# A change to a kernel

A Trainium2 kernel in Tile for eight cores. Each change is traced through the code before it is run; then its result is given, and at the end why.

## The reference

~~~python
import numpy as np
import jax
import jax.numpy as jnp
def _softmax(x, axis=-1):
    return jax.nn.softmax(x, axis=axis)
def _gelu(x):
    return jax.nn.gelu(x, approximate=True)
def _silu(x):
    return jax.nn.silu(x)
def _sigmoid(x):
    return jax.nn.sigmoid(x)
def _layernorm(x, axis=-1, eps=1e-05):
    m = jnp.mean(x, axis=axis, keepdims=True)
    v = jnp.var(x, axis=axis, keepdims=True)
    return (x - m) / jnp.sqrt(v + eps)
def _scatter_add(tgt, idx, src, axis=0):
    return tgt.at[idx].add(src)
def _segment_sum(src, seg, n):
    return jax.ops.segment_sum(src, seg, n)
kernel_name = 'mk_flamingo_gated_d1_seqx_r4_825e32'
def setup_float32(seed: int=0):
    np.random.seed(seed)
    _w = jnp.asarray
    def _rec_inputs():
        import jax
        import jax.numpy as jnp
        _rk = jax.random.key(0)
        x = 7.22e-05 + 1 * jax.random.normal(jax.random.fold_in(_rk, 1), (4, 512, 512), jnp.float32)
        _lenS = 512 - jax.random.randint(jax.random.fold_in(_rk, 7), (4,), 0, max(1, 512 // 4) + 1, jnp.int32)
        _lenS2 = 512 - jax.random.randint(jax.random.fold_in(_rk, 8), (4,), 0, max(1, 512 // 4) + 1, jnp.int32)
        _ctx_1024P = jax.random.normal(jax.random.fold_in(_rk, 11), (4, 16, 256), jnp.float32)
        _ctx_1024c = jax.random.dirichlet(jax.random.fold_in(_rk, 511), 0.3 * jnp.ones((16,), jnp.float32), (4, 512))
        _ctx_1024t = jnp.einsum('bsk,bkd->bsd', _ctx_1024c, _ctx_1024P)
        _ctx_1024t = _ctx_1024t * jax.lax.rsqrt(jnp.mean(jnp.square(_ctx_1024t)) + 1e-12) * 0.953939
        ctx_1024 = 2.81802e-05 + 1.00001 * (_ctx_1024t + 0.3 * jax.random.normal(jax.random.fold_in(_rk, 611), (4, 512, 256), jnp.float32))
        _g = jax.random.normal(jax.random.fold_in(_rk, 9001), (2, 1), jnp.float32)
        _g = jnp.sign(_g) * jnp.maximum(jnp.abs(_g), 1.0) + (_g == 0) * 1.0
        g_xattn = _g[0]
        g_ffn = _g[1]
        return (x, ctx_1024, g_xattn, g_ffn)
    x, ctx_1024, g_xattn, g_ffn = _rec_inputs()
    def _L0_xattn_setup():
        import jax, jax.numpy as jnp
        import numpy as np
        key = jax.random.key(0)
        ks = jax.random.split(key, 6)
        B, L, N, C, D = (8, 128, 512, 256, 128)
        return {'teacher_logits': jax.random.normal(ks[0], (B, L, N), dtype=jnp.float32), 'teacher_features': jax.random.normal(ks[1], (B, N, C), dtype=jnp.float32), 'Wq': jax.random.normal(ks[2], (D, C), dtype=jnp.float32) * (1.0 / np.sqrt(C)), 'bq': jnp.zeros((D,), dtype=jnp.float32), 'Wk': jax.random.normal(ks[3], (D, C), dtype=jnp.float32) * (1.0 / np.sqrt(C)), 'bk': jnp.zeros((D,), dtype=jnp.float32)}
    _L0_xattn_all = _L0_xattn_setup()
    _L0_xattn_in = {k: v for k, v in _L0_xattn_all.items() if k in ('Wq', 'bq', 'Wk', 'bk')}
    del _L0_xattn_all
    def _L0_ffn_setup():
        import jax, jax.numpy as jnp
        import numpy as np
        D_MODEL = 512
        D_EXPERT = 2048
        EPS = 1e-08
        def ternary_quant(w):
            scale = jnp.mean(jnp.abs(w)) + EPS
            q = jnp.clip(jnp.round(w / scale), -1.0, 1.0) * scale
            return w + jax.lax.stop_gradient(q - w)
        key = jax.random.key(0)
        k_x, k_up, k_gate, k_down = jax.random.split(key, 4)
        std_in = 1.0 / np.sqrt(D_MODEL)
        std_exp = 1.0 / np.sqrt(D_EXPERT)
        return {'x': jax.random.normal(k_x, (4, 512, D_MODEL), dtype=jnp.float32), 'W_up': jax.random.normal(k_up, (D_EXPERT, D_MODEL), dtype=jnp.float32) * std_in, 'W_gate': jax.random.normal(k_gate, (D_EXPERT, D_MODEL), dtype=jnp.float32) * std_in, 'W_down': jax.random.normal(k_down, (D_MODEL, D_EXPERT), dtype=jnp.float32) * std_exp}
    _L0_ffn_all = _L0_ffn_setup()
    _L0_ffn_in = {k: v for k, v in _L0_ffn_all.items() if k in ('W_up', 'W_gate', 'W_down')}
    del _L0_ffn_all
    return {'x': x, 'ctx_1024': ctx_1024, 'g_xattn': g_xattn, 'g_ffn': g_ffn, 'L0_xattn_Wq': _L0_xattn_in['Wq'], 'L0_xattn_bq': _L0_xattn_in['bq'], 'L0_xattn_Wk': _L0_xattn_in['Wk'], 'L0_xattn_bk': _L0_xattn_in['bk'], 'L0_ffn_W_up': _L0_ffn_in['W_up'], 'L0_ffn_W_gate': _L0_ffn_in['W_gate'], 'L0_ffn_W_down': _L0_ffn_in['W_down']}
def reference_float32(x, ctx_1024, g_xattn, g_ffn, L0_xattn_Wq, L0_xattn_bq, L0_xattn_Wk, L0_xattn_bk, L0_ffn_W_up, L0_ffn_W_gate, L0_ffn_W_down):
    import jax
    import jax.numpy as jnp
    def _L0_xattn_ref(teacher_logits, teacher_features, Wq, bq, Wk, bk):
        import jax, jax.numpy as jnp
        import numpy as np
        query = jnp.einsum('bnc,dc->bnd', teacher_features, Wq) + bq
        key = jnp.einsum('bnc,dc->bnd', teacher_features, Wk) + bk
        energy = jnp.einsum('bnd,bmd->bnm', query, key)
        attention = jax.nn.softmax(energy, axis=-1)
        x_m = jnp.einsum('bln,bmn->blm', teacher_logits, attention)
        return x_m
    def _L0_ffn_ref(x, W_up, W_gate, W_down):
        import jax, jax.numpy as jnp
        import numpy as np
        D_MODEL = 512
        D_EXPERT = 2048
        EPS = 1e-08
        def ternary_quant(w):
            scale = jnp.mean(jnp.abs(w)) + EPS
            q = jnp.clip(jnp.round(w / scale), -1.0, 1.0) * scale
            return w + jax.lax.stop_gradient(q - w)
        wu = ternary_quant(W_up)
        wg = ternary_quant(W_gate)
        wd = ternary_quant(W_down)
        up = jnp.einsum('bsd,ed->bse', x, wu)
        gate = jnp.einsum('bsd,ed->bse', x, wg)
        hidden = jax.nn.silu(up) * gate
        return jnp.einsum('bse,de->bsd', hidden, wd)
    x = x + jnp.tanh(g_xattn[0]) * _L0_xattn_ref(_layernorm(x, axis=-1), ctx_1024, L0_xattn_Wq, L0_xattn_bq, L0_xattn_Wk, L0_xattn_bk)
    x = x + jnp.tanh(g_ffn[0]) * _L0_ffn_ref(_layernorm(x, axis=-1), L0_ffn_W_up, L0_ffn_W_gate, L0_ffn_W_down)
    return x
_drawn_inputs = setup_float32
def setup_float32(seed=0):
    import zlib
    import numpy as np
    out = dict(_drawn_inputs(seed))
    spreads = {'L0_xattn_bq': (0.0, 0.1), 'L0_xattn_bk': (0.0, 0.1)}
    factors = {}
    for name, (base, spread) in spreads.items():
        noise = np.random.default_rng([zlib.crc32(name.encode()), seed]).standard_normal(out[name].shape)
        drawn = base * np.exp(spread * noise) if base else spread * noise
        out[name] = jnp.asarray(drawn.astype(out[name].dtype))
    for name, factor in factors.items():
        out[name] = (out[name] * factor).astype(out[name].dtype)
    return out
def setup_inputs():
    return {k: jnp.asarray(v).astype(jnp.bfloat16) for k, v in setup_float32(0).items()}
def reference(**inputs):
    out = reference_float32(**{k: v.astype(jnp.float32) for k, v in inputs.items()})
    return jax.tree.map(lambda v: v.astype(jnp.bfloat16), out)
~~~

## The kernel

This version passes the check below.

~~~python
import concourse.bass as bass
import concourse.tile as tile
from concourse import mybir
from concourse.libnrt import PhysicalAddress, get_dma_mask_from_physical, logical_to_physical_core_id
F32 = mybir.dt.float32
BF16 = mybir.dt.bfloat16
U16 = mybir.dt.uint16
ALU = mybir.AluOpType
ACT = mybir.ActivationFunctionType
AX = mybir.AxisListType
ET = mybir.EngineType
G8 = [list(range(8))]
NW = 2048 * 512
def input_shard_spec():
    b = ("core_a", "core_b")
    e = ("core_a", "core_b", "hbm")
    return {
        "x": (b, "hbm", None),
        "ctx_1024": (b, None, None),
        "L0_ffn_W_up": (e, None),
        "L0_ffn_W_gate": (e, None),
        "L0_ffn_W_down": (None, e),
    }
def kernel(tc, ins, outs):
    with (
        tc.sbuf_pool(name="sb", bufs=1) as sb,
        tc.psum_pool(name="ps", bufs=1) as pp,
        tc.manual_schedule(engines={ET.PE, ET.Activation, ET.DVE, ET.Pool, ET.SP}),
    ):
        _body(tc, ins, outs, sb, pp)
def _body(tc, ins, outs, sb, pp):
    nc = tc.nc
    V, S, PE = nc.vector, nc.scalar, nc.tensor
    out = outs[0][:, :, :].flatten_outer_dims()
    x_in = ins["x"][:, :, :].flatten_outer_dims()
    ctx_in = ins["ctx_1024"][:, :, :].flatten_outer_dims()
    def T(shape, dt, name):
        return sb.tile(shape, dt, name=name)
    def PB(k, shape, dt=F32):
        return pp.tile(shape, dt, name=f"bank{k}", tag=f"bank{k}")
    wraw = T([128, 3, 1024], BF16, "wraw")
    xs = T([128, 2, 512], BF16, "xs")
    cs = T([128, 4, 256], BF16, "cs")
    wqk = T([128, 2, 256], BF16, "wqk")
    bqk = T([128, 2], BF16, "bqk")
    gg = T([128, 2], BF16, "gg")
    nc.sync.dma_start(out=cs[:], in_=ctx_in.rearrange("(t p) c -> p t c", p=128))
    nc.sync.dma_start(out=wqk[:, 1], in_=ins["L0_xattn_Wk"][:, :])
    nc.sync.dma_start(out=wqk[:, 0], in_=ins["L0_xattn_Wq"][:, :])
    nc.sync.dma_start(out=wraw[:, 0].rearrange("p (j d) -> p j d", j=2), in_=ins["L0_ffn_W_up"][:, :].rearrange("(j p) d -> p j d", p=128))
    nc.sync.dma_start(out=bqk[:, 0:1], in_=ins["L0_xattn_bq"][:].unsqueeze(1))
    nc.sync.dma_start(out=bqk[:, 1:2], in_=ins["L0_xattn_bk"][:].unsqueeze(1))
    nc.sync.dma_start(out=xs[:], in_=x_in.rearrange("(t p) d -> p t d", p=128))
    nc.sync.dma_start(out=wraw[:, 1].rearrange("p (j d) -> p j d", j=2), in_=ins["L0_ffn_W_gate"][:, :].rearrange("(j p) d -> p j d", p=128))
    nc.sync.dma_start(out=gg[:, 0:1], in_=ins["g_xattn"][:].unsqueeze(0).to_broadcast([128, 1]))
    nc.sync.dma_start(out=gg[:, 1:2], in_=ins["g_ffn"][:].unsqueeze(0).to_broadcast([128, 1]))
    nc.sync.dma_start(out=wraw[:, 2].rearrange("p (t e) -> p t e", t=4), in_=ins["L0_ffn_W_down"][:, :].rearrange("(t p) e -> p t e", p=128))
    S.preload_act_table_set("natural_log_exp_and_others")
    stat_all = T([128, 8, 2], F32, "stat_all")
    stat_d = T([128, 8, 2], F32, "stat_d")
    w_all = [[T([128, 8, 4, 128], BF16, f"w_all{m}{j}") for j in range(2)] for m in range(2)]
    wd_all = [T([128, 8, 512], BF16, f"wd_all{j}") for j in range(2)]
    o_all = [T([128, 8, 256], BF16, f"o_all{k}") for k in range(4)]
    zw = T([128, 128], BF16, "zw")
    nc.vector.memset(zw[:], 0.0)
    with tc.collective(
        replica_groups=G8,
        shared_outs=[stat_all[:], stat_d[:]] + [w_all[m][j][:] for m in range(2) for j in range(2)] + [t[:] for t in wd_all] + [t[:] for t in o_all],
        sems=12,
    ) as cc:
        def bcast(k, dst, src, pat="R p f -> S p R f"):
            n = cc.remote_dma_broadcast_einops(dst, src, remote_sem=cc.sems[k], repeat=pat)
            cc.wait_inc(cc.sems[k], n, acquire=[dst])
        ident = T([128, 128], BF16, "ident")
        V.memset(ident[:], 1.0)
        nc.gpsimd.affine_select(out=ident[:], in_=ident[:], compare_op=ALU.is_equal, fill=0.0, base=0, pattern=[[-1, 128]], channel_multiplier=1)
        onesb = T([128, 128], BF16, "onesb")
        V.memset(onesb[:], 1.0)
        invd = T([128, 128], BF16, "invd")
        V.memset(invd[:], 1.0 / 512)
        ones = T([128, 128], F32, "ones")
        V.memset(ones[:], 1.0)
        pst = T([128, 4], F32, "pst")
        V.memset(pst[:], 0.0)
        c192 = T([128, 1], F32, "c192")
        V.memset(c192[:], 192.0)
        eps = T([128, 1], F32, "eps")
        V.memset(eps[:], 1e-5)
        wmp = PB(1, [128, 128])
        def warm(n, o=wmp[:]):
            for _ in range(n):
                PE.matmul(o, zw[:], zw[:], start=True, stop=True)
        warm(23)
        cT = T([128, 2, 512], BF16, "cT")
        pc = [PB(3, [128, 512], BF16), PB(4, [128, 512], BF16)]
        for c in range(2):
            for t in range(4):
                PE.transpose(pc[c][:, t * 128:(t + 1) * 128], cs[:, t, c * 128:(c + 1) * 128], ident[:])
        wqkT = T([128, 2, 2, 128], BF16, "wqkT")
        pw = [PB(2, [128, 2, 128], BF16), PB(7, [128, 2, 128], BF16)]
        for m in (1, 0):
            for c in range(2):
                PE.transpose(pw[m][:, c], wqk[:, m, c * 128:(c + 1) * 128], ident[:])
        S.copy(cT[:, 0], pc[0][:])
        V.tensor_copy(cT[:, 1], pc[1][:])
        S.copy(wqkT[:, 1], pw[1][:])
        V.tensor_copy(wqkT[:, 0], pw[0][:])
        bqf = T([128, 2], F32, "bqf")
        V.tensor_copy(bqf[:], bqk[:])
        tg = T([128, 2], F32, "tg")
        warm(6)
        B = [5, 6, 3, 4]
        qkT = T([128, 2, 512], BF16, "qkT")
        pq = [[PB(B[2 - 2 * m + n], [128, 256]) for n in range(2)] for m in range(2)]
        for m in (1, 0):
            for n in range(2):
                for c in range(2):
                    PE.matmul(pq[m][n][:], wqkT[:, m, c], cT[:, c, n * 256:(n + 1) * 256], start=(c == 0), stop=(c == 1))
        wabs = T([128, 3, 1024], U16, "wabs")
        wTp = [None] * 3
        def w_abs(m):
            V.tensor_scalar(out=wabs[:, m], in0=wraw[:, m].bitcast(U16), scalar1=0x7FFF, scalar2=None, op0=ALU.bitwise_and)
        def w_transpose(m, bank):
            wTp[m] = PB(bank, [128, 1024], BF16)
            for j in range(2):
                for t in range(4):
                    if m < 2:
                        src = wraw[:, m].rearrange("p (j d) -> p j d", j=2)[:, j, t * 128:(t + 1) * 128]
                    else:
                        src = wraw[:, 2].rearrange("p (t e) -> p t e", t=4)[:, t, j * 128:(j + 1) * 128]
                    PE.transpose(wTp[m][:, (j * 4 + t) * 128:(j * 4 + t + 1) * 128], src, ident[:])
        def w_sum(m):
            for k in range(8):
                PE.matmul(misc[:, m:m + 1], wabs[:, m, k * 128:(k + 1) * 128].bitcast(BF16), onesb[:, 0:1], start=(k == 0), stop=(k == 7))
        pxt = PB(2, [128, 4, 256], BF16)
        for t in range(2):
            for j in range(4):
                PE.transpose(pxt[:, j, t * 128:(t + 1) * 128], xs[:, t, j * 128:(j + 1) * 128], ident[:])
        w_abs(0)
        for m in (1, 0):
            S.activation(out=qkT[:, m, 0:256], in_=pq[m][0][:], func=ACT.Identity, bias=bqf[:, m:m + 1])
            V.tensor_scalar(out=qkT[:, m, 256:512], in0=pq[m][1][:], scalar1=bqf[:, m:m + 1], scalar2=None, op0=ALU.add)
        misc = PB(7, [128, 512])
        w_sum(0)
        S.activation(out=tg[:], in_=gg[:], func=ACT.Exp, scale=2.0)
        xT = T([128, 4, 256], BF16, "xT")
        S.copy(xT[:], pxt[:])
        w_abs(1)
        V.tensor_scalar(out=tg[:], in0=tg[:], scalar1=1.0, scalar2=None, op0=ALU.add)
        V.reciprocal(tg[:], tg[:])
        V.tensor_scalar(out=tg[:], in0=tg[:], scalar1=-2.0, scalar2=1.0, op0=ALU.mult, op1=ALU.add)
        warm(7)
        P = T([128, 4, 512], BF16, "P")
        PT = T([128, 4, 512], BF16, "PT")
        nmx = T([128, 4], F32, "nmx")
        Z = T([128, 4], F32, "Z")
        dc = T([128, 4], F32, "dc")
        dcb = T([128, 4], BF16, "dcb")
        D = T([128, 4, 128], BF16, "D")
        pe = [None] * 4
        def energy(i):
            pe[i] = PB(B[i], [128, 512])
            PE.matmul(pe[i][:], qkT[:, 0, i * 128:(i + 1) * 128], qkT[:, 1], start=True, stop=True)
        def rowmax(i):
            V.tensor_reduce(out=nmx[:, i:i + 1], in_=pe[i][:], axis=AX.X, op=ALU.max, negate=True)
        def expo(i):
            S.activation(out=P[:, i], in_=pe[i][:], func=ACT.Exp, bias=nmx[:, i:i + 1], accum_out=Z[:, i:i + 1])
        def recip(i):
            V.reciprocal(dc[:, i:i + 1], Z[:, i:i + 1])
        def diag(i):
            V.tensor_scalar(out=D[:, i], in0=ident[:], scalar1=dc[:, i:i + 1], scalar2=tg[:, 0:1], op0=ALU.mult, op1=ALU.mult)
            nc.gpsimd.tensor_scalar(out=dcb[:, i:i + 1], in0=dc[:, i:i + 1], scalar1=tg[:, 0:1], scalar2=1.0 / 512, op0=ALU.mult, op1=ALU.mult)
        def ptrans(i, pt):
            for j in range(4):
                PE.matmul(pt[:, j], P[:, i, j * 128:(j + 1) * 128], D[:, i], start=True, stop=True)
        def pcol(i):
            for j in range(4):
                PE.matmul(misc[:, 64 + j * 4 + i:65 + j * 4 + i], P[:, i, j * 128:(j + 1) * 128], dcb[:, i:i + 1], start=True, stop=True)
        def pevac(i, pt, eng):
            if eng is V:
                V.tensor_copy(PT[:, :, i * 128:(i + 1) * 128], pt[:])
            else:
                S.copy(PT[:, :, i * 128:(i + 1) * 128], pt[:])
        scl = T([128, 4], F32, "scl")
        inv = T([128, 4], F32, "inv")
        qa = [T([128, 512], BF16, f"qa{k}") for k in range(6)]
        qw = [T([128, 512], BF16, f"qw{k}") for k in range(6)]
        def q_round(m, j, eng):
            k = m * 2 + j
            src = wTp[m][:, j * 512:(j + 1) * 512]
            if eng is V:
                V.tensor_scalar(out=qa[k][:], in0=src, scalar1=inv[:, m:m + 1], scalar2=192.0, op0=ALU.mult, op1=ALU.add)
            else:
                S.activation(out=qa[k][:], in_=src, func=ACT.Identity, scale=inv[:, m:m + 1], bias=c192[:])
        def q_clip(m, j):
            k = m * 2 + j
            V.tensor_scalar(out=qa[k][:], in0=qa[k][:], scalar1=193.0, scalar2=191.0, op0=ALU.min, op1=ALU.max)
        def q_send(m, j):
            k = m * 2 + j
            V.tensor_scalar(out=qw[k][:], in0=qa[k][:], scalar1=192.0, scalar2=None, op0=ALU.subtract)
            dst = wd_all[j][:] if m == 2 else w_all[m][j][:].rearrange("p r t e -> p r (t e)")
            bcast(2 + k, dst, qw[k][:])
        def pt_bank(i):
            return PB(B[i], [128, 4, 128])
        energy(0)
        energy(1)
        w_sum(1)
        energy(2)
        energy(3)
        w_transpose(0, 0)
        w_transpose(1, 1)
        rowmax(0)
        V.tensor_copy(pst[:, 0:2], misc[:, 0:2])
        bcast(0, stat_all[:], pst[:, 0:2])
        for i in range(1, 4):
            rowmax(i)
        for i in range(4):
            expo(i)
        gram = PB(2, [128, 2, 128])
        for t in range(2):
            for j in range(4):
                c = xT[:, j, t * 128:(t + 1) * 128]
                PE.matmul(gram[:, t], c, c, start=(j == 0), stop=(j == 3))
        PE.matmul(misc[:, 8:24], ones[:], stat_all[:].rearrange("p r f -> p (r f)"), start=True, stop=True)
        for t in range(2):
            for j in range(4):
                PE.matmul(misc[:, 128 + t:129 + t], xT[:, j, t * 128:(t + 1) * 128], invd[:, 0:1], start=(j == 0), stop=(j == 3))
        pts = [pt_bank(0)]
        warm(8, pts[0][:, 0])
        mx = T([128, 2], F32, "mx")
        mxb = T([128, 2], BF16, "mxb")
        xx = T([128, 128], F32, "xx")
        ssq = T([128, 2], F32, "ssq")
        var = T([128, 2], F32, "var")
        lv = T([128, 2], F32, "lv")
        sd = T([128, 2], F32, "sd")
        R1 = T([128, 2], F32, "R1")
        e2 = T([128, 2], F32, "e2")
        ml = T([128, 2], F32, "ml")
        Ds = T([128, 2, 128], BF16, "Ds")
        De = T([128, 2, 128], BF16, "De")
        V.tensor_reduce(out=scl[:, 0:2], in_=misc[:, 8:24].rearrange("p (r f) -> p f r", r=8), axis=AX.X, op=ALU.add)
        recip(0)
        V.tensor_scalar(out=scl[:, 0:2], in0=scl[:, 0:2], scalar1=1.0 / NW, scalar2=1e-8, op0=ALU.mult, op1=ALU.add)
        diag(0)
        V.reciprocal(inv[:, 0:2], scl[:, 0:2])
        recip(1)
        ptrans(0, pts[0])
        V.tensor_copy(mx[:], misc[:, 128:130])
        q_round(0, 0, V)
        diag(1)
        q_clip(0, 0)
        recip(2)
        q_send(0, 0)
        pts.append(pt_bank(1))
        warm(6, pts[1][:, 0])
        ptrans(1, pts[1])
        diag(2)
        for t in range(2):
            V.tensor_tensor_reduce(out=xx[:], in0=gram[:, t], in1=ident[:], scale=1.0, scalar=0.0, op0=ALU.mult, op1=ALU.add, accum_out=ssq[:, t:t + 1])
        pts.append(pt_bank(2))
        warm(6, pts[2][:, 0])
        ptrans(2, pts[2])
        V.tensor_tensor(out=var[:], in0=mx[:], in1=mx[:], op=ALU.mult)
        recip(3)
        V.scalar_tensor_tensor(out=var[:], in0=ssq[:], scalar=1.0 / 512, in1=var[:], op0=ALU.mult, op1=ALU.subtract)
        diag(3)
        V.tensor_copy(mxb[:], mx[:])
        pevac(0, pts[0], S)
        pevac(1, pts[1], S)
        S.activation(out=lv[:], in_=var[:], func=ACT.Ln, bias=eps[:])
        S.activation(out=sd[:], in_=lv[:], func=ACT.Exp, scale=0.5)
        pevac(2, pts[2], V)
        x2T = [None] * 4
        def xmix(i):
            x2T[i] = PB(B[i], [128, 256])
            for j in range(4):
                PE.matmul(x2T[i][:], PT[:, j, i * 128:(i + 1) * 128], xT[:, j], start=(j == 0), stop=False)
        def xadd(i):
            for t in range(2):
                PE.matmul(x2T[i][:, t * 128:(t + 1) * 128], xs[:, t, i * 128:(i + 1) * 128], Ds[:, t], start=False, stop=(t == 1))
        xmix(0)
        pts.append(pt_bank(3))
        ptrans(3, pts[3])
        pevac(3, pts[3], S)
        for i in range(4):
            pcol(i)
        for t in range(2):
            V.tensor_scalar(out=Ds[:, t], in0=ident[:], scalar1=sd[:, t:t + 1], scalar2=None, op0=ALU.mult)
        abb = T([128, 4], BF16, "abb")
        with nc.allow_low_precision("bf16 like the probabilities themselves"):
            V.tensor_reduce(out=abb[:], in_=misc[:, 64:80].rearrange("p (j i) -> p j i", i=4), axis=AX.X, op=ALU.add)
        q_round(1, 0, V)
        V.tensor_scalar(out=e2[:], in0=var[:], scalar1=1e-5, scalar2=1e-5, op0=ALU.add, op1=ALU.mult)
        q_clip(1, 0)
        w_abs(2)
        q_send(1, 0)
        q_round(0, 1, V)
        xmix(1)
        pM = misc[:, 256:512]
        for j in range(4):
            PE.matmul(pM, abb[:, j:j + 1].to_broadcast([128, 128]), xT[:, j], start=(j == 0), stop=False)
        for t in range(2):
            PE.matmul(pM[:, t * 128:(t + 1) * 128], mxb[:, t:t + 1].to_broadcast([128, 128]), Ds[:, t], start=False, stop=(t == 1))
        mean = T([128, 256], F32, "mean")
        S.copy(mean[:], pM)
        xadd(0)
        xadd(1)
        xmix(2)
        xadd(2)
        xmix(3)
        xadd(3)
        w_sum(2)
        hT = T([128, 4, 256], BF16, "hT")
        sq = T([128, 4, 256], BF16, "sq")
        for i in range(4):
            V.tensor_tensor(out=hT[:, i], in0=x2T[i][:], in1=mean[:], op=ALU.subtract)
            S.activation(out=sq[:, i], in_=hT[:, i], func=ACT.Square)
        S.activation(out=R1[:], in_=lv[:], func=ACT.Exp, scale=-0.5)
        for t in range(2):
            V.tensor_scalar(out=De[:, t], in0=ident[:], scalar1=e2[:, t:t + 1], scalar2=None, op0=ALU.mult)
        V.tensor_copy(pst[:, 2:3], misc[:, 2:3])
        bcast(1, stat_d[:], pst[:, 2:4])
        V.tensor_scalar(out=ml[:], in0=mx[:], scalar1=tg[:, 0:1], scalar2=None, op0=ALU.mult)
        q_clip(0, 1)
        q_round(1, 1, V)
        q_send(0, 1)
        q_clip(1, 1)
        q_send(1, 1)
        def proj(m, j, r2, bank):
            b = PB(bank, [128, 2, 256])
            for u in range(2):
                for t in range(4):
                    PE.matmul(b[:, u], w_all[m][j][:, r2 * 2 + u, t], hT[:, t], start=(t == 0), stop=(t == 3))
            return b
        ups = [PB(2, [128, 2, 256]), PB(B[0], [128, 2, 256])]
        for u in range(2):
            for t in range(4):
                for r2 in range(2):
                    PE.matmul(ups[r2][:, u], w_all[0][0][:, r2 * 2 + u, t], hT[:, t], start=(t == 0), stop=(t == 3))
        pv = PB(7, [128, 512])
        for j in range(4):
            PE.matmul(pv[:, 0:256], invd[:], sq[:, j], start=(j == 0), stop=False)
        for t in range(2):
            PE.matmul(pv[:, t * 128:(t + 1) * 128], onesb[:], De[:, t], start=False, stop=(t == 1))
        for t in range(2):
            for j in range(4):
                PE.matmul(pv[:, 256 + t:257 + t], sq[:, j, t * 128:(t + 1) * 128], invd[:, 0:1], start=(j == 0), stop=False)
            PE.matmul(pv[:, 256 + t:257 + t], De[:, t], onesb[:, 0:1], start=False, stop=True)
            for j in range(4):
                PE.matmul(pv[:, 258 + t:259 + t], xT[:, j, t * 128:(t + 1) * 128], abb[:, j:j + 1], start=(j == 0), stop=(j == 3))
        Rx = T([128, 258], F32, "Rx")
        R = Rx[:, 0:256]
        Rl = Rx[:, 256:258]
        S.activation(out=Rx[:], in_=pv[:, 0:258], func=ACT.Ln)
        S.activation(out=Rx[:], in_=Rx[:], func=ACT.Exp, scale=-0.5)
        S.preload_act_table_set("silu_and_others")
        V.tensor_tensor(out=ml[:], in0=pv[:, 258:260], in1=ml[:], op=ALU.subtract)
        V.tensor_tensor(out=ml[:], in0=ml[:], in1=R1[:], op=ALU.mult)
        V.tensor_tensor(out=ml[:], in0=ml[:], in1=mx[:], op=ALU.add)
        hid = T([128, 2, 8, 256], BF16, "hid")
        def flat(a):
            return a.rearrange("p a b -> p (a b)")
        def upscale(pu):
            su = sb.tile([128, 2, 256], F32, name="su", tag="su", bufs=3)
            V.tensor_tensor(out=su[:], in0=pu[:], in1=R.unsqueeze(1).to_broadcast([128, 2, 256]), op=ALU.mult)
            sl = sb.tile([128, 512], F32, name="sl", tag="sl", bufs=4)
            S.activation(out=sl[:], in_=flat(su[:]), func=ACT.Silu, scale=scl[:, 0:1])
            return sl
        def gated(j, r2, sl, pg):
            V.tensor_tensor(out=flat(hid[:, j, r2 * 2:r2 * 2 + 2]), in0=sl[:], in1=flat(pg[:]), op=ALU.mult)
        ups.append(proj(0, 0, 2, B[1]))
        ups.append(proj(0, 0, 3, B[2]))
        w_transpose(2, 0)
        sls = [upscale(u) for u in ups[:3]]
        gs = [proj(1, 0, 0, B[3])]
        gated(0, 0, sls[0], gs[0])
        sls.append(upscale(ups[3]))
        gs.append(proj(1, 0, 1, 1))
        gated(0, 1, sls[1], gs[1])
        gs.append(proj(1, 0, 2, 2))
        gated(0, 2, sls[2], gs[2])
        PE.matmul(pv[:, 272:288], ones[:], stat_d[:].rearrange("p r f -> p (r f)"), start=True, stop=True)
        V.tensor_reduce(out=scl[:, 2:3], in_=pv[:, 272:288].rearrange("p (r f) -> p f r", r=8)[:, 0:1], axis=AX.X, op=ALU.add)
        V.tensor_scalar(out=scl[:, 2:3], in0=scl[:, 2:3], scalar1=1.0 / NW, scalar2=1e-8, op0=ALU.mult, op1=ALU.add)
        V.reciprocal(inv[:, 2:3], scl[:, 2:3])
        for j in range(2):
            q_round(2, j, V)
            q_clip(2, j)
            q_send(2, j)
        gs.append(proj(1, 0, 3, B[0]))
        gated(0, 3, sls[3], gs[3])
        cf = T([128, 2], F32, "cf")
        V.tensor_scalar(out=cf[:], in0=Rl, scalar1=scl[:, 1:2], scalar2=scl[:, 2:3], op0=ALU.mult, op1=ALU.mult)
        V.tensor_scalar(out=cf[:], in0=cf[:], scalar1=tg[:, 1:2], scalar2=None, op0=ALU.mult)
        pu = proj(0, 1, 0, B[1])
        sl = upscale(pu)
        pg = proj(1, 1, 0, B[2])
        gated(1, 0, sl, pg)
        x2 = T([128, 2, 512], F32, "x2")
        ph = PB(7, [128, 2, 512], BF16)
        for t in range(2):
            for i in range(4):
                PE.transpose(ph[:, t, i * 128:(i + 1) * 128], hT[:, i, t * 128:(t + 1) * 128], ident[:])
        for t in range(2):
            S.activation(out=x2[:, t], in_=ph[:, t], func=ACT.Identity, scale=R1[:, t:t + 1], bias=ml[:, t:t + 1])
        order = [B[3], 1, 2, B[0], 0, B[1]]
        for r2 in range(1, 4):
            pu = proj(0, 1, r2, order[2 * r2 - 2])
            sl = upscale(pu)
            pg = proj(1, 1, r2, order[2 * r2 - 1])
            gated(1, r2, sl, pg)
        om = T([128, 2, 512], BF16, "om")
        for t in range(2):
            for c in range(2):
                po = PB([B[2], B[3], 1, 2][t * 2 + c], [128, 256])
                cc_ = slice(c * 256, (c + 1) * 256)
                for j in range(2):
                    for r in range(8):
                        PE.matmul(po[:], hid[:, j, r, t * 128:(t + 1) * 128], wd_all[j][:, r, cc_], start=(j == 0 and r == 0), stop=(j == 1 and r == 7))
                V.scalar_tensor_tensor(out=om[:, t, cc_], in0=po[:], scalar=cf[:, t:t + 1], in1=x2[:, t, cc_], op0=ALU.mult, op1=ALU.add)
        outv = out.rearrange("(r t p) d -> t p r d", r=8, t=2)
        for arm in tc.SwitchCoreId([ET.Pool, ET.SP], n=256):
            rank = arm.logical % 8
            phys = [logical_to_physical_core_id(arm.logical - rank + r, arm.node_id_4, trn_type="TRN2") for r in range(8)]
            dst = PhysicalAddress.from_phys(phys[0])
            mask = [get_dma_mask_from_physical(p, phys[0]) for p in phys]
            total = sum(bin(m).count("1") for m in mask[1:])
            for t in range(2):
                for c in range(2):
                    cc_ = slice(c * 256, (c + 1) * 256)
                    k = t * 2 + c
                    if rank:
                        cc.remote_dma(
                            o_all[k][:, rank],
                            om[:, t, cc_],
                            remote_sem=cc.sems[8 + k],
                            pid=dst.pnc,
                            routing_id=dst.rid,
                            dma_engine_mask=mask[rank],
                        )
                    else:
                        nc.sync.dma_start(out=outv[t][:, 0, cc_], in_=om[:, t, cc_])
                        cc.wait_inc(cc.sems[8 + k], total, acquire=[o_all[k][:]])
                        nc.sync.dma_start(out=outv[t][:, 1:8, cc_], in_=o_all[k][:, 1:8])
~~~

## The check

Each version is built for the chip and then run in the instruction-level simulator with its race detector on. The run must end, and the outputs must be finite and agree with the reference within bounds. A version can fail by a data race, a semaphore race, a deadlock, NaN or inf, wrong values, a read of memory that it has not written, or a refusal by the build. The simulator fills memory that was never written with NaN and refuses most reads of bytes that still belong to an earlier tile. Tile gives a tile its slot at its first write; tiles of one tag take their slots in the order in which the code first writes them, while other ready work may be reordered; a deadlock over slots is found when the kernel is built.

## Change 1, to the kernel above

~~~diff
--- before.py
+++ after.py
@@ -60,13 +60,13 @@
     stat_d = T([128, 8, 2], F32, "stat_d")
     w_all = [[T([128, 8, 4, 128], BF16, f"w_all{m}{j}") for j in range(2)] for m in range(2)]
     wd_all = [T([128, 8, 512], BF16, f"wd_all{j}") for j in range(2)]
-    o_all = [T([128, 8, 256], BF16, f"o_all{k}") for k in range(4)]
+    o_all = [T([128, 8, n], BF16, f"o_all{k}") for k, n in enumerate((256, 256, 256, 128, 128))]
     zw = T([128, 128], BF16, "zw")
     nc.vector.memset(zw[:], 0.0)
     with tc.collective(
         replica_groups=G8,
         shared_outs=[stat_all[:], stat_d[:]] + [w_all[m][j][:] for m in range(2) for j in range(2)] + [t[:] for t in wd_all] + [t[:] for t in o_all],
-        sems=12,
+        sems=13,
     ) as cc:
         def bcast(k, dst, src, pat="R p f -> S p R f"):
             n = cc.remote_dma_broadcast_einops(dst, src, remote_sem=cc.sems[k], repeat=pat)
@@ -129,27 +129,31 @@
                     else:
                         src = wraw[:, 2].rearrange("p (t e) -> p t e", t=4)[:, t, j * 128:(j + 1) * 128]
                     PE.transpose(wTp[m][:, (j * 4 + t) * 128:(j * 4 + t + 1) * 128], src, ident[:])
-        def w_sum(m):
+        def w_sum(m, o=None):
+            o = misc[:, m:m + 1] if o is None else o
             for k in range(8):
-                PE.matmul(misc[:, m:m + 1], wabs[:, m, k * 128:(k + 1) * 128].bitcast(BF16), onesb[:, 0:1], start=(k == 0), stop=(k == 7))
+                PE.matmul(o, wabs[:, m, k * 128:(k + 1) * 128].bitcast(BF16), onesb[:, 0:1], start=(k == 0), stop=(k == 7))
         pxt = PB(2, [128, 4, 256], BF16)
         for t in range(2):
             for j in range(4):
                 PE.transpose(pxt[:, j, t * 128:(t + 1) * 128], xs[:, t, j * 128:(j + 1) * 128], ident[:])
         w_abs(0)
+        misc = PB(7, [128, 512])
+        w_sum(0)
         for m in (1, 0):
             S.activation(out=qkT[:, m, 0:256], in_=pq[m][0][:], func=ACT.Identity, bias=bqf[:, m:m + 1])
             V.tensor_scalar(out=qkT[:, m, 256:512], in0=pq[m][1][:], scalar1=bqf[:, m:m + 1], scalar2=None, op0=ALU.add)
-        misc = PB(7, [128, 512])
-        w_sum(0)
+            if m == 1:
+                w_abs(1)
+                w_sum(1)
         S.activation(out=tg[:], in_=gg[:], func=ACT.Exp, scale=2.0)
         xT = T([128, 4, 256], BF16, "xT")
         S.copy(xT[:], pxt[:])
-        w_abs(1)
         V.tensor_scalar(out=tg[:], in0=tg[:], scalar1=1.0, scalar2=None, op0=ALU.add)
+        V.tensor_copy(pst[:, 0:2], misc[:, 0:2])
+        bcast(0, stat_all[:], pst[:, 0:2])
         V.reciprocal(tg[:], tg[:])
         V.tensor_scalar(out=tg[:], in0=tg[:], scalar1=-2.0, scalar2=1.0, op0=ALU.mult, op1=ALU.add)
-        warm(7)
         P = T([128, 4, 512], BF16, "P")
         PT = T([128, 4, 512], BF16, "PT")
         nmx = T([128, 4], F32, "nmx")
@@ -202,34 +206,9 @@
             bcast(2 + k, dst, qw[k][:])
         def pt_bank(i):
             return PB(B[i], [128, 4, 128])
-        energy(0)
-        energy(1)
-        w_sum(1)
-        energy(2)
-        energy(3)
-        w_transpose(0, 0)
-        w_transpose(1, 1)
-        rowmax(0)
-        V.tensor_copy(pst[:, 0:2], misc[:, 0:2])
-        bcast(0, stat_all[:], pst[:, 0:2])
-        for i in range(1, 4):
-            rowmax(i)
-        for i in range(4):
-            expo(i)
-        gram = PB(2, [128, 2, 128])
-        for t in range(2):
-            for j in range(4):
-                c = xT[:, j, t * 128:(t + 1) * 128]
-                PE.matmul(gram[:, t], c, c, start=(j == 0), stop=(j == 3))
-        PE.matmul(misc[:, 8:24], ones[:], stat_all[:].rearrange("p r f -> p (r f)"), start=True, stop=True)
-        for t in range(2):
-            for j in range(4):
-                PE.matmul(misc[:, 128 + t:129 + t], xT[:, j, t * 128:(t + 1) * 128], invd[:, 0:1], start=(j == 0), stop=(j == 3))
-        pts = [pt_bank(0)]
-        warm(8, pts[0][:, 0])
         mx = T([128, 2], F32, "mx")
         mxb = T([128, 2], BF16, "mxb")
-        xx = T([128, 128], F32, "xx")
+        xx = T([128, 2, 128], F32, "xx")
         ssq = T([128, 2], F32, "ssq")
         var = T([128, 2], F32, "var")
         lv = T([128, 2], F32, "lv")
@@ -239,38 +218,60 @@
         ml = T([128, 2], F32, "ml")
         Ds = T([128, 2, 128], BF16, "Ds")
         De = T([128, 2, 128], BF16, "De")
+        for i in range(4):
+            energy(i)
+        w_transpose(0, 0)
+        w_transpose(1, 1)
+        rowmax(0)
+        V.tensor_scalar(out=tg[:], in0=tg[:], scalar1=-2.0, scalar2=1.0, op0=ALU.mult, op1=ALU.add)
+        PE.matmul(misc[:, 8:24], ones[:], stat_all[:].rearrange("p r f -> p (r f)"), start=True, stop=True)
+        rowmax(1)
         V.tensor_reduce(out=scl[:, 0:2], in_=misc[:, 8:24].rearrange("p (r f) -> p f r", r=8), axis=AX.X, op=ALU.add)
+        rowmax(2)
+        V.tensor_scalar(out=scl[:, 0:2], in0=scl[:, 0:2], scalar1=1.0 / NW, scalar2=1e-8, op0=ALU.mult, op1=ALU.add)
+        for i in range(3):
+            expo(i)
         recip(0)
-        V.tensor_scalar(out=scl[:, 0:2], in0=scl[:, 0:2], scalar1=1.0 / NW, scalar2=1e-8, op0=ALU.mult, op1=ALU.add)
+        rowmax(3)
+        V.reciprocal(inv[:, 0:2], scl[:, 0:2])
         diag(0)
-        V.reciprocal(inv[:, 0:2], scl[:, 0:2])
         recip(1)
+        expo(3)
+        gram = PB(2, [128, 2, 128])
+        for t in range(2):
+            for j in range(4):
+                c = xT[:, j, t * 128:(t + 1) * 128]
+                PE.matmul(gram[:, t], c, c, start=(j == 0), stop=(j == 3))
+        for t in range(2):
+            for j in range(4):
+                PE.matmul(misc[:, 128 + t:129 + t], xT[:, j, t * 128:(t + 1) * 128], invd[:, 0:1], start=(j == 0), stop=(j == 3))
+        pts = [pt_bank(0)]
+        warm(4, pts[0][:, 0])
         ptrans(0, pts[0])
-        V.tensor_copy(mx[:], misc[:, 128:130])
+        pevac(0, pts[0], S)
         q_round(0, 0, V)
         diag(1)
+        pts.append(pt_bank(1))
+        warm(4, pts[1][:, 0])
+        ptrans(1, pts[1])
+        pevac(1, pts[1], S)
         q_clip(0, 0)
         recip(2)
+        V.tensor_copy(mx[:], misc[:, 128:130])
         q_send(0, 0)
-        pts.append(pt_bank(1))
-        warm(6, pts[1][:, 0])
-        ptrans(1, pts[1])
         diag(2)
-        for t in range(2):
-            V.tensor_tensor_reduce(out=xx[:], in0=gram[:, t], in1=ident[:], scale=1.0, scalar=0.0, op0=ALU.mult, op1=ALU.add, accum_out=ssq[:, t:t + 1])
         pts.append(pt_bank(2))
-        warm(6, pts[2][:, 0])
         ptrans(2, pts[2])
+        recip(3)
+        V.tensor_tensor_reduce(out=xx[:, 0], in0=gram[:, 0], in1=ident[:], scale=1.0, scalar=0.0, op0=ALU.mult, op1=ALU.add, accum_out=ssq[:, 0:1])
+        diag(3)
+        V.tensor_tensor_reduce(out=xx[:, 1], in0=gram[:, 1], in1=ident[:], scale=1.0, scalar=0.0, op0=ALU.mult, op1=ALU.add, accum_out=ssq[:, 1:2])
         V.tensor_tensor(out=var[:], in0=mx[:], in1=mx[:], op=ALU.mult)
-        recip(3)
+        V.tensor_copy(mxb[:], mx[:])
         V.scalar_tensor_tensor(out=var[:], in0=ssq[:], scalar=1.0 / 512, in1=var[:], op0=ALU.mult, op1=ALU.subtract)
-        diag(3)
-        V.tensor_copy(mxb[:], mx[:])
-        pevac(0, pts[0], S)
-        pevac(1, pts[1], S)
+        pevac(2, pts[2], S)
         S.activation(out=lv[:], in_=var[:], func=ACT.Ln, bias=eps[:])
         S.activation(out=sd[:], in_=lv[:], func=ACT.Exp, scale=0.5)
-        pevac(2, pts[2], V)
         x2T = [None] * 4
         def xmix(i):
             x2T[i] = PB(B[i], [128, 256])
@@ -283,20 +284,19 @@
         pts.append(pt_bank(3))
         ptrans(3, pts[3])
         pevac(3, pts[3], S)
+        xmix(1)
         for i in range(4):
             pcol(i)
+        q_round(1, 0, V)
         for t in range(2):
             V.tensor_scalar(out=Ds[:, t], in0=ident[:], scalar1=sd[:, t:t + 1], scalar2=None, op0=ALU.mult)
         abb = T([128, 4], BF16, "abb")
         with nc.allow_low_precision("bf16 like the probabilities themselves"):
             V.tensor_reduce(out=abb[:], in_=misc[:, 64:80].rearrange("p (j i) -> p j i", i=4), axis=AX.X, op=ALU.add)
-        q_round(1, 0, V)
+        q_clip(1, 0)
         V.tensor_scalar(out=e2[:], in0=var[:], scalar1=1e-5, scalar2=1e-5, op0=ALU.add, op1=ALU.mult)
-        q_clip(1, 0)
-        w_abs(2)
         q_send(1, 0)
-        q_round(0, 1, V)
-        xmix(1)
+        xmix(2)
         pM = misc[:, 256:512]
         for j in range(4):
             PE.matmul(pM, abb[:, j:j + 1].to_broadcast([128, 128]), xT[:, j], start=(j == 0), stop=False)
@@ -304,29 +304,23 @@
             PE.matmul(pM[:, t * 128:(t + 1) * 128], mxb[:, t:t + 1].to_broadcast([128, 128]), Ds[:, t], start=False, stop=(t == 1))
         mean = T([128, 256], F32, "mean")
         S.copy(mean[:], pM)
-        xadd(0)
-        xadd(1)
-        xmix(2)
-        xadd(2)
+        for i in range(3):
+            xadd(i)
         xmix(3)
         xadd(3)
-        w_sum(2)
         hT = T([128, 4, 256], BF16, "hT")
         sq = T([128, 4, 256], BF16, "sq")
+        for t in range(2):
+            V.tensor_scalar(out=De[:, t], in0=ident[:], scalar1=e2[:, t:t + 1], scalar2=None, op0=ALU.mult)
         for i in range(4):
             V.tensor_tensor(out=hT[:, i], in0=x2T[i][:], in1=mean[:], op=ALU.subtract)
             S.activation(out=sq[:, i], in_=hT[:, i], func=ACT.Square)
         S.activation(out=R1[:], in_=lv[:], func=ACT.Exp, scale=-0.5)
-        for t in range(2):
-            V.tensor_scalar(out=De[:, t], in0=ident[:], scalar1=e2[:, t:t + 1], scalar2=None, op0=ALU.mult)
-        V.tensor_copy(pst[:, 2:3], misc[:, 2:3])
-        bcast(1, stat_d[:], pst[:, 2:4])
+        w_abs(2)
+        q_round(0, 1, V)
         V.tensor_scalar(out=ml[:], in0=mx[:], scalar1=tg[:, 0:1], scalar2=None, op0=ALU.mult)
         q_clip(0, 1)
         q_round(1, 1, V)
-        q_send(0, 1)
-        q_clip(1, 1)
-        q_send(1, 1)
         def proj(m, j, r2, bank):
             b = PB(bank, [128, 2, 256])
             for u in range(2):
@@ -347,6 +341,12 @@
             for j in range(4):
                 PE.matmul(pv[:, 256 + t:257 + t], sq[:, j, t * 128:(t + 1) * 128], invd[:, 0:1], start=(j == 0), stop=False)
             PE.matmul(pv[:, 256 + t:257 + t], De[:, t], onesb[:, 0:1], start=False, stop=True)
+        w_sum(2, pv[:, 264:265])
+        V.tensor_copy(pst[:, 2:3], pv[:, 264:265])
+        bcast(1, stat_d[:], pst[:, 2:4])
+        q_send(0, 1)
+        q_clip(1, 1)
+        for t in range(2):
             for j in range(4):
                 PE.matmul(pv[:, 258 + t:259 + t], xT[:, j, t * 128:(t + 1) * 128], abb[:, j:j + 1], start=(j == 0), stop=(j == 3))
         Rx = T([128, 258], F32, "Rx")
@@ -358,6 +358,7 @@
         V.tensor_tensor(out=ml[:], in0=pv[:, 258:260], in1=ml[:], op=ALU.subtract)
         V.tensor_tensor(out=ml[:], in0=ml[:], in1=R1[:], op=ALU.mult)
         V.tensor_tensor(out=ml[:], in0=ml[:], in1=mx[:], op=ALU.add)
+        q_send(1, 1)
         hid = T([128, 2, 8, 256], BF16, "hid")
         def flat(a):
             return a.rearrange("p a b -> p (a b)")
@@ -380,6 +381,10 @@
         gated(0, 1, sls[1], gs[1])
         gs.append(proj(1, 0, 2, 2))
         gated(0, 2, sls[2], gs[2])
+        gs.append(proj(1, 0, 3, B[0]))
+        pu = [proj(0, 1, 0, B[1])]
+        sl = [upscale(pu[0])]
+        gated(0, 3, sls[3], gs[3])
         PE.matmul(pv[:, 272:288], ones[:], stat_d[:].rearrange("p r f -> p (r f)"), start=True, stop=True)
         V.tensor_reduce(out=scl[:, 2:3], in_=pv[:, 272:288].rearrange("p (r f) -> p f r", r=8)[:, 0:1], axis=AX.X, op=ALU.add)
         V.tensor_scalar(out=scl[:, 2:3], in0=scl[:, 2:3], scalar1=1.0 / NW, scalar2=1e-8, op0=ALU.mult, op1=ALU.add)
@@ -388,16 +393,11 @@
             q_round(2, j, V)
             q_clip(2, j)
             q_send(2, j)
-        gs.append(proj(1, 0, 3, B[0]))
-        gated(0, 3, sls[3], gs[3])
         cf = T([128, 2], F32, "cf")
         V.tensor_scalar(out=cf[:], in0=Rl, scalar1=scl[:, 1:2], scalar2=scl[:, 2:3], op0=ALU.mult, op1=ALU.mult)
         V.tensor_scalar(out=cf[:], in0=cf[:], scalar1=tg[:, 1:2], scalar2=None, op0=ALU.mult)
-        pu = proj(0, 1, 0, B[1])
-        sl = upscale(pu)
-        pg = proj(1, 1, 0, B[2])
-        gated(1, 0, sl, pg)
         x2 = T([128, 2, 512], F32, "x2")
+        pg = [proj(1, 1, 0, B[2])]
         ph = PB(7, [128, 2, 512], BF16)
         for t in range(2):
             for i in range(4):
@@ -406,19 +406,19 @@
             S.activation(out=x2[:, t], in_=ph[:, t], func=ACT.Identity, scale=R1[:, t:t + 1], bias=ml[:, t:t + 1])
         order = [B[3], 1, 2, B[0], 0, B[1]]
         for r2 in range(1, 4):
-            pu = proj(0, 1, r2, order[2 * r2 - 2])
-            sl = upscale(pu)
-            pg = proj(1, 1, r2, order[2 * r2 - 1])
-            gated(1, r2, sl, pg)
+            pu.append(proj(0, 1, r2, order[2 * r2 - 2]))
+            sl.append(upscale(pu[r2]))
+            gated(1, r2 - 1, sl[r2 - 1], pg[r2 - 1])
+            pg.append(proj(1, 1, r2, order[2 * r2 - 1]))
+        gated(1, 3, sl[3], pg[3])
         om = T([128, 2, 512], BF16, "om")
-        for t in range(2):
-            for c in range(2):
-                po = PB([B[2], B[3], 1, 2][t * 2 + c], [128, 256])
-                cc_ = slice(c * 256, (c + 1) * 256)
-                for j in range(2):
-                    for r in range(8):
-                        PE.matmul(po[:], hid[:, j, r, t * 128:(t + 1) * 128], wd_all[j][:, r, cc_], start=(j == 0 and r == 0), stop=(j == 1 and r == 7))
-                V.scalar_tensor_tensor(out=om[:, t, cc_], in0=po[:], scalar=cf[:, t:t + 1], in1=x2[:, t, cc_], op0=ALU.mult, op1=ALU.add)
+        pieces = [(0, 0, 256), (0, 256, 512), (1, 0, 256), (1, 256, 384), (1, 384, 512)]
+        for k, (t, lo, hi) in enumerate(pieces):
+            po = PB([B[2], B[3], 1, 2, B[0]][k], [128, hi - lo])
+            for j in range(2):
+                for r in range(8):
+                    PE.matmul(po[:], hid[:, j, r, t * 128:(t + 1) * 128], wd_all[j][:, r, lo:hi], start=(j == 0 and r == 0), stop=(j == 1 and r == 7))
+            V.scalar_tensor_tensor(out=om[:, t, lo:hi], in0=po[:], scalar=cf[:, t:t + 1], in1=x2[:, t, lo:hi], op0=ALU.mult, op1=ALU.add)
         outv = out.rearrange("(r t p) d -> t p r d", r=8, t=2)
         for arm in tc.SwitchCoreId([ET.Pool, ET.SP], n=256):
             rank = arm.logical % 8
@@ -426,20 +426,17 @@
             dst = PhysicalAddress.from_phys(phys[0])
             mask = [get_dma_mask_from_physical(p, phys[0]) for p in phys]
             total = sum(bin(m).count("1") for m in mask[1:])
-            for t in range(2):
-                for c in range(2):
-                    cc_ = slice(c * 256, (c + 1) * 256)
-                    k = t * 2 + c
-                    if rank:
-                        cc.remote_dma(
-                            o_all[k][:, rank],
-                            om[:, t, cc_],
-                            remote_sem=cc.sems[8 + k],
-                            pid=dst.pnc,
-                            routing_id=dst.rid,
-                            dma_engine_mask=mask[rank],
-                        )
-                    else:
-                        nc.sync.dma_start(out=outv[t][:, 0, cc_], in_=om[:, t, cc_])
-                        cc.wait_inc(cc.sems[8 + k], total, acquire=[o_all[k][:]])
-                        nc.sync.dma_start(out=outv[t][:, 1:8, cc_], in_=o_all[k][:, 1:8])
+            for k, (t, lo, hi) in enumerate(pieces):
+                if rank:
+                    cc.remote_dma(
+                        o_all[k][:, rank],
+                        om[:, t, lo:hi],
+                        remote_sem=cc.sems[8 + k],
+                        pid=dst.pnc,
+                        routing_id=dst.rid,
+                        dma_engine_mask=mask[rank],
+                    )
+                else:
+                    nc.sync.dma_start(out=outv[t][:, 0, lo:hi], in_=om[:, t, lo:hi])
+                    cc.wait_inc(cc.sems[8 + k], total, acquire=[o_all[k][:]])
+                    nc.sync.dma_start(out=outv[t][:, 1:8, lo:hi], in_=o_all[k][:, 1:8])
~~~

### Trace

1. The diff, hunk by hunk.
 - `o_all` becomes five buffers of 256, 256, 256, 128, 128 columns; `sems` goes 12 to 13.
 - `w_sum` takes an optional output.
 - `misc` (bank 7) and `w_sum(0)` move ahead of the `qkT` evacuation. `w_abs(1)` and `w_sum(1)` move inside it. The `pst`/`bcast(0, ...)` pair moves up beside the `tg` arithmetic, and `warm(7)` goes.
 - The energy/rowmax/exp block is removed and rewritten lower down, with `xx` as [128, 2, 128] and a `tensor_scalar` on `tg` after `rowmax(0)`.
 - `ptrans`, `pevac`, `recip`, `diag` are interleaved anew; `pevac(2, ...)` moves to ScalarE.
 - `xmix(1)`, `xmix(2)`, `De`, `w_abs(2)`, `q_round(0, 1)` move.
 - `w_sum(2)` writes `pv[:, 264:265]`, and `bcast(1, ...)` and two sends follow it.
 - Projections, `sl` slots and gating are pipelined by one; output is five pieces on semaphores 8 to 12.

2. Output buffers. `pieces` has k = 0..4 with widths 256, 256, 256, 128, 128, equal to the `o_all` widths. k=0 sends `om[:, 0, 0:256]` into `o_all[0][:, rank]`, k=2 sends row t=1 columns 0:256, k=4 sends 384:512. The highest semaphore is 8+4 = 12, inside 13. Total columns stay 1024, so that space is unchanged; `xx` adds 512 bytes. Each output column is stored once for rank 0 and once for ranks 1:8.

3. Early `misc`. Does bank 7 still hold `pw[1]`? Its reader is `S.copy(wqkT[:, 1], pw[1][:])`, which precedes the `pq` matmuls that consume `wqkT`, so PE has that dependency already behind it. `w_sum(1)` waits for `w_abs(1)` on VectorE, which follows only the m=1 evacuation; that needs `pq[1]`, done earlier on PE. No cycle appears. `w_sum(1)` clears bank 7's bits with its `start`, but column 0's group is complete and data survives a clear. `pst[:, 0:2]` is then copied from both finished columns.

4. The `tg` chain, line by line. ScalarE: `S.activation(out=tg[:], in_=gg[:], func=ACT.Exp, scale=2.0)` gives e = exp(2g). VectorE adds 1, giving e+1. Then come `pst` and the broadcast, then `V.reciprocal(tg[:], tg[:])`, giving 1/(e+1). The next line in the new file is a context line, hence kept: `V.tensor_scalar(out=tg[:], in0=tg[:], scalar1=-2.0, scalar2=1.0, op0=ALU.mult, op1=ALU.add)`. It gives 1 - 2/(e+1) = tanh(g). Only `warm(7)` is deleted after it.

5. Is the added `tg` line after `rowmax(0)` a move of that line? The diff has no minus line carrying it; the deletions there are `warm(7)` and, lower, the energy block. So both copies execute, in place, on VectorE. The second yields 1 - 2·tanh(g). For g = 1, tanh is 0.762 and `tg` becomes -0.523; for g = -1, -0.762 becomes 2.523. A fixed point needs tanh(g) = 1/3, while setup forces |g| at least 1, so |tanh(g)| is at least about 0.76 for both gates.

6. Do later readers see the second value? `diag(0)`, with `scalar2=tg[:, 0:1]`, comes after the added line on VectorE, as do `dcb` (it reads `dc`, written later still), `ml` and `cf` with `tg[:, 1:2]`. Nothing rewrites `tg` afterwards, so every use takes 1 - 2·tanh(g). The attention term in `x2T`, `abb` and the mean, and the FFN term through `cf`, are all scaled wrongly by factors far from 1. Everything stays finite.

7. Could something stop the run earlier? Softmax order: VectorE runs `rowmax(0)`, `rowmax(1)`, the `scl` reduce (awaiting the stat matmul), `rowmax(2)`, `recip(0)`, `rowmax(3)`. ScalarE runs `expo(0..2)` then `expo(3)`. `recip(0)` needs `expo(0)`, which needs only `rowmax(0)`; `expo(3)` needs `rowmax(3)`. PE finishes all four energies first. The stat matmul needs the peers' first broadcast, which each core issues before any wait on peers' data. No loop.

8. Banks for the transposes: `pts[0]` takes bank 5 after `expo(0)`; `xmix(0)` retakes it after `pevac(0, pts[0], S)`; `xmix(1)` takes 6 after `pevac(1, ...)`, `xmix(2)` takes 3 after `pevac(2, ...)`, all ahead on ScalarE. `pts[3]` takes bank 4 after `expo(3)`, and `xmix(3)` follows `pevac(3, ...)`. Open `x2T` groups sit in separate banks, and the `pM` and `pcol` starts touch only bank 7, so no partial sum loses its bits.

9. `w_sum(2, pv[:, 264:265])`: are any groups in bank 7 open? Columns 0:256 ended with the `De` matmuls and 256/257 with `stop=True`; 258/259 start later. The Trainium skill's PSUM page says `first_mm` clears the bank's bits and not its data, so finished columns survive. `w_abs(2)` is on VectorE before the `pst` copy, so PE is not left waiting on a later instruction.

10. Late slots. `sl` has 4 slots: the fifth write, `upscale(pu[0])`, reuses `sls[0]`, last read by `gated(0, 0, ...)`, already issued. In the loop, r2=1 gates unit 0 before bank 1 is rewritten; r2=2 uses banks 2 and 5 after `gated(0, 2)` and `gated(0, 3)`; r2=3 uses 0 after `q_round(2, ...)` and 6 after its upscale. The five `po` banks 3, 4, 1, 2, 5 were last read by `gated(1, 0)`, `upscale(pu[1])`, `gated(1, 1)`, `upscale(pu[2])`, `gated(1, 2)`, all issued earlier.

11. Weighing: reordering, slots, semaphores and shapes close on printed lines. The doubled affine on `tg` occurs on every schedule and turns both gates into 1 - 2·tanh(g). The forecast is that the run ends with finite outputs that miss the reference by far.

Verdict before the run: it gives wrong values (chance of passing: 3 in 100).

### Result

The version gave wrong values.

~~~text
AssertionError: relative error 1.038934e+00 > 2e-2
assert 1.0389337540060644 < 0.02
~~~

## Trying a fix

Steps 4 to 6 found this fault. The relative error 1.038934 against 2e-2 fits finite outputs whose gates took the affine -2.0, 1.0 twice. One copy must go; the kept context line is removed, because the copy after `rowmax(0)` is the move the change intended.

~~~diff
--- before.py
+++ after.py
@@ -154,5 +154,4 @@
         bcast(0, stat_all[:], pst[:, 0:2])
         V.reciprocal(tg[:], tg[:])
-        V.tensor_scalar(out=tg[:], in0=tg[:], scalar1=-2.0, scalar2=1.0, op0=ALU.mult, op1=ALU.add)
         P = T([128, 4, 512], BF16, "P")
         PT = T([128, 4, 512], BF16, "PT")
~~~

`tg` now goes through exp, plus one, reciprocal and one affine, so it holds tanh(g) before `diag(0)`, the `dcb` writes, `ml` and `cf` read it. No tile, bank, semaphore or count changes. The remaining risk is a second numeric or ordering fault in the rearranged schedule that the large error hid; the bank 7 groups and slot reuses give no sign of one. Chance of passing: 93 in 100.

The patched version passed the check.

The pass confirms that the doubled affine alone caused the wrong values, and that the rest of the change holds as scheduled in the simulator; the patched version was not run on a chip. The patch cures the fault and gives up nothing of the change. Deleting the copy after `rowmax(0)` would give `tg` the same value, but would take back that move; no run tested it.

## Why change 1 failed

The rule is plain arithmetic on an in-place update: `tg` is both input and output of the line, so each execution maps t to 1 - 2t, and only the first turns the reciprocal into tanh(g). In the starting kernel the line stood once, ahead of every reader.

A chip executes the same two instructions, so it too would compute wrong gates (not run).

The trace in hindsight. The trace's forecast was right. Step 5 decided it: the added `tg` line has no matching minus line, so both copies execute. Step 4 set up the chain that makes the first copy already tanh(g). Recounted with tanh(1) = 0.7616, the values in step 5 hold: 1 - 2·0.7616 = -0.523 and 1 + 2·0.7616 = 2.523; the rounded 0.762 would give -0.524 and 2.524.

The doubts on slots, the five output pieces, `pv[:, 264:265]` and the moved `bcast(1, ...)` are settled for the simulator, since the patched version keeps all of these and differs from the failing one only in the one deleted line. No step rested on left-out lines.

To carry over. When a change reschedules an in-place update such as `tg = -2*tg + 1`, match each added copy with a removed one; if the old line remains as context, apply the update twice by hand and compare with the reference.
